# A change to a kernel

A Trainium2 kernel in raw Bass. Each change is traced through the code before it is run; then its result is given, and at the end why.

## The kernel

This version passes the check below. Parts that the changes do not touch are left out, as marked.

~~~python
from contextlib import ExitStack
import concourse.bass as bass
from concourse import mybir
F32 = mybir.dt.float32
I32 = mybir.dt.int32
U32 = mybir.dt.uint32
BF16 = mybir.dt.bfloat16
ALU = mybir.AluOpType
ACT = mybir.ActivationFunctionType
AX = mybir.AxisListType
P = 128
R = 125
J = 4
C = R * J
D = 256
DB = D // P
# ... lines 17 to 20 left out
def wide(row, j=J):
    return row.unsqueeze(1).broadcast_to([row.shape[0], j, row.shape[1]])
def wait(e, s, value):
    e.wait_ge(s, value)
    e.nop(nofuse=True)
def transposes(e, K, out, rows, blocks, width=P):
# ... lines 27 to 33 left out
        mm = e.matmul(out, w[:, k, m * P:(m + 1) * P], xT[:, k, :],
                      start=first and k == 0, stop=last and k == blocks - 1)
# ... lines 36 to 50 left out
def agg_rows(e, out, aggT, ident):
    for j in range(J):
        for k in range(DB):
            mm = e.transpose(out[0:R, j, k * P:(k + 1) * P], aggT[:, k, j * R:(j + 1) * R], ident[:, :])
    return mm
# ... lines 56 to 94 left out
def scopes(nc, ctx, name):
    def sb(n, s, d=F32):
        return ctx.enter_context(nc.sbuf_tensor(f"{name}_{n}", s, d))
    def ps(n, s, d=F32):
        return ctx.enter_context(nc.psum_tensor(f"{name}_{n}", s, d))
# ... lines 100 to 109 left out
def load_constants(nc, K, A):
# ... lines 111 to 125 left out
        K[n] = sb(n, [P, m.shape[0] // P, m.shape[1]])
    for n, m in cols.items():
        K[n] = sb(n, [P, m.shape[0] // P])
    for n, m in rows.items():
        K[n] = sb(n, [R, m.shape[0]])
    K["ident"] = sb("ident", [P, P])
    K["mhalf"] = sb("mhalf", [R, J])
    with ExitStack() as ctx:
        sem = scopes(nc, ctx, "const")[2]
        s_w, s_i0, s_i1 = sem("s_w"), sem("s_i0"), sem("s_i1")
        block = ctx.enter_context(nc.Block())
        @block.sync
        def _(e):
# ... lines 139 to 143 left out
            for n, m in rows.items():
                e.dma_start(K[n][:, :], m.unsqueeze(0).broadcast_to([R, m.shape[0]])).then_inc(s_w, 16)
            e.wait_ge(s_w, 16 * (len(mats) + len(cols) + len(rows)))
        @block.gpsimd
        def _(e):
            e.memset(K["mhalf"][:, :], -0.5)
            e.memset(K["ident"][:, :], 0.0).then_inc(s_i0, 1)
# ... lines 151 to 153 left out
def dense(nc, K, A, N, riding):
    chunks = N // C
    RING = 2
    with ExitStack() as ctx:
        sb, ps, sem = scopes(nc, ctx, "dense")
# ... lines 159 to 169 left out
        LF, LB, LO = (ln_buffers(sb, sem, n) for n in ("front", "back", "last"))
# ... lines 171 to 227 left out
        def pe_group(e, c, part, g):
            groups = back1 if part == 1 else back2
            w, xin, nb, m, _, _, _ = groups[g]
# ... lines 231 to 233 left out
            for k in range(nb):
                if first:
                    e.wait_ge(s_ev, at - nb + k + 1 + RING)
# ... lines 237 to 342 left out
        def _(e):
            def front_0(c):
                e.drain()
                e.wait_ge(s_skip, c + 1)
                e.tensor_tensor(u[:, :, :], pGr[0:R, :, :], wide(K["bskip"][:, :]), ALU.add).then_inc(s_u, 1)
# ... lines 348 to 373 left out
            def back_2_bias(c):
                e.drain()
                e.wait_ge(s_z, c + 1)
                e.tensor_tensor(z[:, :, :], pO[0:R, :, :], wide(K["b3"][:, :]), ALU.add).then_inc(s_za, 1)
# ... lines 378 to 406 left out
        def _(e):
            e.sem_inc(s_st, 1)
            def front_0(c):
                e.drain()
                e.wait_ge(s_x, 16 * c + 16)
                e.tensor_tensor(xb[:, :, :], xr[:, :, :], wide(K["beta0"][:, :]), ALU.add).then_inc(s_xb0, 1)
# ... lines 413 to 415 left out
                e.tensor_tensor(v[:, :, :], x1[:, :, :], wide(K["bias1"][:, :]), ALU.add).then_inc(s_y, 1)
                e.tensor_tensor(xb[:, :, :], x1[:, :, :], wide(K["beta1"][:, :]), ALU.add).then_inc(s_xb1, 1)
            def front_1(c):
# ... lines 419 to 423 left out
                e.tensor_tensor(t3[:, :, :], x2[:, :, :], wide(K["b_out"][:, :]), ALU.add).then_inc(s_tb, 1)
# ... lines 425 to 444 left out
def load_segments(nc, K, name, S, i, seg):
    with ExitStack() as ctx:
# ... lines 447 to 450 left out
        def _(e):
            e.dma_start(seg[:], S["seg"][i:i + 1, :].broadcast_to([P, K["E"] + 1])).then_inc(s_ld, 16)
            e.wait_ge(s_ld, 16)
def prepare(nc, K, A, S):
    E, N = K["E"], K["N"]
# ... lines 456 to 459 left out
    def stages(ctx):
        sb, ps, sem = scopes(nc, ctx, "prep")
# ... lines 462 to 572 left out
        def segments(e, t, part):
# ... lines 574 to 580 left out
            if part == 2:
                e.drain()
                counts = keyI[0:2, :].bitcast(F32)
                e.tensor_tensor_scan(counts, first[0:2, 0:E], one[0:2, 0:1].broadcast_to([2, E]), 0.0,
                                     ALU.mult, ALU.add).then_inc(s_cnt, 1)
                e.drain()
        def turn_rows(e, t, part):
            if part == 0:
                e.wait_ge(s_cnt, 1)
                e.dma_start(S["seg"], first[0:2, :]).then_inc(s_line, 16)
# ... lines 591 to 688 left out
                e.tensor_tensor(K["norm3"][:], dinv[0][:], dinv[1][:], ALU.mult)
# ... lines 690 to 711 left out
def att_weights(nc, K, A):
    with ExitStack() as ctx:
        sb, ps, sem = scopes(nc, ctx, "att")
# ... lines 715 to 727 left out
        def _(e):
            e.wait_ge(s_ld, 64)
            for n, out in (("src", K["WAs"]), ("dst", K["WAd"])):
                e.drain()
                e.tensor_tensor(prod[:], K["W"][:, :, :], att[n][:].unsqueeze(1).broadcast_to([P, DB, D]), ALU.mult)
# ... lines 733 to 735 left out
            e.tensor_tensor(prod[0:64, 0, :], We[:], att["edge"][0:64, :], ALU.mult)
# ... lines 737 to 739 left out
        def _(e):
# ... lines 741 to 744 left out
            for t, w in ((K["rep0"], 64), (K["rep1"], 32)):
                e.memset(t[:], 1.0)
                keep(t[:], 0, [[1, D]], -w)
                keep(t[:], w - 1, [[-1, D]], w)
# ... lines 749 to 751 left out
LANES = 2
def pipeline(e, base, pairs, load, rest, head=None):
    load(base)
    with e.Fori(base, base + pairs - 1) as i:
        if head:
            head(i)
        load(i + 1)
        rest(i)
# ... lines 760 to 765 stand in the diff
def gather(e, table, idx, idxb, buf, n, s_idx, t, s_row):
    e.tensor_copy(idxb[:], idx[:, bass.ds(n * J, J)]).then_inc(s_idx, 1)
    wait(e, s_idx, t)
    for j in range(J):
        e.indirect_dma_start(buf[:, j, :], None, table, bass.IndirectOffsetOnAxis(ap=idxb[:, j:j + 1], axis=0))\
            .then_inc(s_row, 16)
def edge_scan(e, seg, n, src, agg, carry, blocks):
    for k in range(blocks):
        e.tensor_tensor_scan(agg[:, k, :], seg[:, bass.ds(n * C, C)], src[:, k, 0:C], carry[:, k:k + 1],
                             ALU.mult, ALU.add)
    e.drain()
    return e.tensor_copy(carry[:, 0:blocks], agg[:, :, C - 1])
def times_columns(e, rows, col, n, width):
    return e.tensor_tensor(rows[:], rows[:], col[:, bass.ds(n * J, J)].unsqueeze(2).broadcast_to([R, J, width]),
                           ALU.mult)
def value_chunk(S, n):
    return S["V"][bass.ds(n, 1)].rearrange("o p k c -> p (o k) c")
def lane_scopes(nc, ctx, name):
    sb, ps, sem = scopes(nc, ctx, name)
    lanes = range(LANES)
    return ((lambda n, s, d=F32: [sb(f"{n}{u}", s, d) for u in lanes]),
            (lambda n, s, d=F32: [ps(f"{n}{u}", s, d) for u in lanes]),
            (lambda n: [sem(f"{n}{u}") for u in lanes]), sb, sem)
def scores0(nc, K, A, S, alpha):
    with ExitStack() as ctx:
        sb, ps, sem, _, _ = lane_scopes(nc, ctx, "sc0")
        ms, ow = sb("ms", [R, J, D]), sb("ow", [R, J, D])
        idxm, idxo = sb("idxm", [R, J], U32), sb("idxo", [R, J], U32)
        msT, owT, qT, vT, prod = (sb(n, [P, DB, C]) for n in ("msT", "owT", "qT", "vT", "prod"))
        pA, pB = ps("pA", [P, DB, 512]), ps("pB", [P, DB, 512])
# ... lines 796 to 799 left out
        pairs = K["E"] // C // LANES
        lanes = range(LANES)
        @block.sync
        def _(e):
            with e.Fori(0, pairs) as i:
                for u in lanes:
                    wait(e, s_vc[u], i + 1)
                    e.dma_start(value_chunk(S, i * LANES + u), vT[u][:]).then_inc(s_st[u], 16)
# ... lines 808 to 821 left out
        def _(e):
            for u in lanes:
                e.sem_inc(s_alc[u], 1)
            with e.Fori(0, pairs) as i:
                for u in lanes:
# ... lines 827 to 830 left out
                    transposes(e, K, pB[u], ow[u], DB).then_inc(s_T[u], 1)
# ... lines 832 to 870 left out
        def _(e):
            with e.Fori(0, pairs) as i:
# ... lines 873 to 880 left out
                for u in lanes:
                    wait(e, s_al[u], i + 1)
                    e.tensor_scalar(alpha[0:4, bass.ds((i * LANES + u) * C, C)], pB[u][0:4, 0, 0:C], 0.125, None,
                                    ALU.mult).then_inc(s_alc[u], 1)
def scores1(nc, K, A, S, alpha, adst):
    with ExitStack() as ctx:
        sb, ps, sem, _, _ = lane_scopes(nc, ctx, "sc1")
        ms, ow, ea = sb("ms", [R, J, D]), sb("ow", [R, J, D]), sb("ea", [R, J, 64])
        idxm, idxe = sb("idxm", [R, J], U32), sb("idxe", [R, J], U32)
        msT, owT, vT = (sb(n, [P, DB, C]) for n in ("msT", "owT", "vT"))
        eaT = sb("eaT", [64, C])
        pA, pB = ps("pA", [P, DB, 512]), ps("pB", [P, DB, 512])
        s_im, s_ie, s_rm, s_re, s_lin, s_T, s_Tc, s_To, s_Toc, s_al, s_v, s_vc, s_alc, s_st = (
            sem(n) for n in ("s_im", "s_ie", "s_rm", "s_re", "s_lin", "s_T", "s_Tc", "s_To", "s_Toc", "s_al",
                             "s_v", "s_vc", "s_alc", "s_st"))
        block = ctx.enter_context(nc.Block())
        pairs = K["E"] // C // LANES
        lanes = range(LANES)
        @block.sync
        def _(e):
            def load(i):
                for u in lanes:
                    before(e, s_To[u], i)
                    e.dma_start(ow[u][:], rows_of(S["X1"], i * LANES + u)).then_inc(s_lin[u], 16)
            def store(i):
                for u in lanes:
                    wait(e, s_vc[u], i + 1)
                    e.dma_start(value_chunk(S, i * LANES + u), vT[u][:]).then_inc(s_st[u], 16)
# ... lines 909 to 923 left out
        def _(e):
            for u in lanes:
                e.sem_inc(s_alc[u], 1)
            with e.Fori(0, pairs) as i:
# ... lines 928 to 933 left out
                for u in lanes:
                    e.wait_ge(s_lin[u], i * 16 + 16)
                    e.wait_ge(s_Tc[u], i + 1)
                    transposes(e, K, pB[u], ow[u], DB).then_inc(s_To[u], 1)
# ... lines 938 to 951 left out
        def _(e):
            with e.Fori(0, pairs) as i:
# ... lines 954 to 960 left out
                for u in lanes:
                    e.wait_ge(s_v[u], i + 1)
                    e.wait_ge(s_st[u], i * 16 + 1)
                    e.activation(vT[u][:], pA[u][:, :, 0:C], ACT.Copy).then_inc(s_vc[u], 1)
# ... lines 965 to 972 left out
def softmax(nc, K, name, H, seg, alpha, adst):
    E = K["E"]
    with ExitStack() as ctx:
        sb, ps, sem = scopes(nc, ctx, name)
# ... lines 977 to 979 left out
        al, fr, mm, sg = alpha[0:H, :], far[0:H, :], m[0:H, :], seg[0:H, :]
# ... lines 981 to 1016 left out
def layer0_rows(nc, K, A, S, seg, attn):
    with ExitStack() as ctx:
        sb, ps, sem, sb1, sem1 = lane_scopes(nc, ctx, "l0")
        ow, xb, y, v, x1 = (sb(n, [R, J, D]) for n in ("ow", "xb", "y", "v", "x1"))
        idxb = sb("idxb", [R, J], U32)
        owT, vT, agg = (sb(n, [P, DB, C]) for n in ("owT", "vT", "agg"))
        carry = sb1("carry", [P, DB])
        pT, pE = ps("pT", [P, DB, 512]), ps("pE", [P, DB, 512])
        pR = [p[:, :, :].rearrange("p a (b d) -> p (a b) d", d=D) for p in pE]
        L = [ln_buffers(lambda n, s, u=u: sb1(f"{n}{u}", s), lambda n, u=u: sem1(f"{n}{u}"), "l0")
             for u in range(LANES)]
        s_idx, s_row, s_lin, s_T, s_Tc, s_ex, s_ag, s_r, s_u, s_g, s_xb, s_t, s_x1, s_st = (
            sem(n) for n in ("s_idx", "s_row", "s_lin", "s_T", "s_Tc", "s_ex", "s_ag", "s_r", "s_u",
                             "s_g", "s_xb", "s_t", "s_x1", "s_st"))
        block = ctx.enter_context(nc.Block())
        pairs = K["E"] // C // LANES
        lanes = range(LANES)
        parts = ((0, True), (pairs, False))
        @block.sync
        def _(e):
# ... lines 1037 to 1040 left out
            def load(i):
                for u in lanes:
                    before(e, s_ag[u], i)
                    e.dma_start(vT[u][:], value_chunk(S, i * LANES + u)).then_inc(s_lin[u], 16)
# ... lines 1045 to 1049 left out
        def _(e):
            for u in lanes:
                e.sem_inc(s_st[u], 1)
            for base, msg in parts:
# ... lines 1054 to 1059 left out
                def head(i):
                    for u in lanes:
                        wait(e, s_row[u], i * (16 * J) + 16 * J)
                        e.tensor_tensor(xb[u][:], ow[u][:], wide(K["beta0"][:, :]), ALU.add).then_inc(s_xb[u], 1)
                def rest(i):
                    for half in (1, 2):
                        for u in lanes:
                            ln_pool(e, K, L[u], 2 * i + half)
                pipeline(e, base, pairs, load, rest, head)
        @block.tensor
        def _(e):
            for base, msg in parts:
                with e.Fori(base, base + pairs) as i:
                    for u in lanes:
                        wait(e, s_u[u], i + 1)
                        if msg:
                            for m in range(DB):
                                mm = e.matmul(pE[u][:, m, 0:C], K["rep0"][:, m * P:(m + 1) * P],
                                              attn[0:4, bass.ds((i * LANES + u) * C, C)], start=True, stop=True)
                            mm.then_inc(s_ex[u], 1)
                        e.wait_ge(s_row[u], i * (16 * J) + 16 * J)
                        transposes(e, K, pT[u], ow[u], DB).then_inc(s_T[u], 1)
                    for u in lanes:
                        if msg:
                            e.wait_ge(s_ag[u], i + 1)
                        e.wait_ge(s_Tc[u], i + 1)
                        product_rows(e, pR[u], K["Wskip"], owT[u], DB, agg[u] if msg else None, K["ident"])\
                            .then_inc(s_r[u], 1)
        @block.scalar
        def _(e):
            with e.Fori(0, 2 * pairs) as i:
                for u in lanes:
                    e.wait_ge(s_T[u], i + 1)
                    e.activation(owT[u][:], pT[u][:, :, 0:C], ACT.Copy).then_inc(s_Tc[u], 1)
                for u in lanes:
                    e.wait_ge(s_u[u], i + 2)
                    e.activation(v[u][:], y[u][:], ACT.Gelu).then_inc(s_g[u], 1)
        @block.vector
        def _(e):
            e.memset(carry[:], 0.0)
# ... lines 1100 to 1115 stand in the diff
                            .then_inc(s_u[u], 1)
# ... lines 1117 to 1122 stand in the diff
                    for u in lanes:
                        e.wait_ge(s_t[u], i + 1)
                        ln_stats(e, L[u], 2 * i + 2, y[u])
# ... lines 1126 to 1131 stand in the diff
        x1, xb, y, v, x2, h = (sb(n, [R, J, D]) for n in ("x1", "xb", "y", "v", "x2", "h"))
# ... lines 1133 to 1140 stand in the diff
        s_lin, s_v, s_ex, s_ag, s_r, s_y, s_xb, s_ya, s_t, s_x2, s_T, s_Tc, s_h, s_hc, s_st, s_sth = (
            sem(n) for n in ("s_lin", "s_v", "s_ex", "s_ag", "s_r", "s_y", "s_xb", "s_ya", "s_t", "s_x2",
                             "s_T", "s_Tc", "s_h", "s_hc", "s_st", "s_sth"))
        block = ctx.enter_context(nc.Block())
        pairs = K["E"] // C // LANES
        lanes = range(LANES)
        parts = ((0, True), (pairs, False))
        @block.sync
        def _(e):
            e.dma_start(b_in[:], A["L2_gnn_b_in"].unsqueeze(0).broadcast_to([R, D])).then_inc(s_b, 16)
            for base, msg in parts:
                def load(i):
                    for u in lanes:
                        before(e, s_xb[u], i)
                        e.dma_start(x1[u][:], rows_of(S["X1"], i * LANES + u)).then_inc(s_lin[u], 16)
                        if msg:
                            before(e, s_ag[u], i)
                            e.dma_start(vT[u][:], value_chunk(S, i * LANES + u)).then_inc(s_v[u], 16)
                def store(i):
# ... lines 1160 to 1162 left out
                    for u in lanes:
                        wait(e, s_hc[u], i + 2)
                        e.dma_start(rows_of(S["H"][0], i * LANES + u), h[u][:]).then_inc(s_sth[u], 16)
                pipeline(e, base, pairs, load, store)
            for u in lanes:
                e.wait_ge(s_st[u], 32 * pairs + 1)
                e.wait_ge(s_sth[u], 32 * pairs + 1)
        @block.gpsimd
        def _(e):
            for u in lanes:
                e.sem_inc(s_st[u], 1)
                e.sem_inc(s_sth[u], 1)
            with e.Fori(0, 2 * pairs) as i:
                e.drain()
                for u in lanes:
                    wait(e, s_lin[u], i * 16 + 16)
                    e.tensor_tensor(y[u][:], x1[u][:], wide(K["bias1"][:, :]), ALU.add).then_inc(s_y[u], 1)
                for u in lanes:
                    e.tensor_tensor(xb[u][:], x1[u][:], wide(K["beta1"][:, :]), ALU.add).then_inc(s_xb[u], 1)
                for half in (1, 2):
                    for u in lanes:
                        ln_pool(e, K, L[u], 2 * i + half)
        @block.tensor
        def _(e):
# ... lines 1187 to 1206 stand in the diff
        def _(e):
            with e.Fori(0, 2 * pairs) as i:
                for u in lanes:
                    e.wait_ge(s_T[u], i + 1)
                    e.activation(x2T[u][:], pT[u][:, :, 0:C], ACT.Copy).then_inc(s_Tc[u], 1)
        @block.vector
        def _(e):
            e.memset(carry[:], 0.0)
# ... lines 1215 to 1239 stand in the diff
                    for u in lanes:
                        e.wait_ge(s_t[u], i + 1)
                        ln_stats(e, L[u], 2 * i + 2, v[u])
# ... lines 1243 to 1252 stand in the diff
        sb, ps, sem, sb1, sem1 = lane_scopes(nc, ctx, f"l2{l}")
        ow, ms, h, x2, y, x3 = (sb(n, [R, J, D]) for n in ("ow", "ms", "h", "x2", "y", "x3"))
        bias = sb1("bias", [R, D])
        idxm, idxo = sb("idxm", [R, J], U32), sb("idxo", [R, J], U32)
        owT, agg, hT = (sb(n, [P, DB, C]) for n in ("owT", "agg", "hT"))
        carry = sb1("carry", [P, DB])
        pT, pM = ps("pT", [P, DB, 512]), ps("pM", [P, DB, 512])
        pR = [p[:, :, :].rearrange("p a (b d) -> p (a b) d", d=D) for p in pM]
# ... lines 1261 to 1263 left out
        s_im, s_io, s_own, s_ownG, s_x2, s_x2G, s_msg, s_w, s_T, s_M, s_Tc, s_ag, s_r = (
            sem(n) for n in ("s_im", "s_io", "s_own", "s_ownG", "s_x2", "s_x2G", "s_msg", "s_w", "s_T", "s_M",
                             "s_Tc", "s_ag", "s_r"))
        s_b1, s_h, s_hTc, s_o, s_ob, s_x3, s_st = (
            sem(n) for n in ("s_b1", "s_h", "s_hTc", "s_o", "s_ob", "s_x3", "s_st"))
        block = ctx.enter_context(nc.Block())
        pairs = K["E"] // C // LANES
        lanes = range(LANES)
        parts = ((0, False), (pairs, True))
# ... lines 1273 to 1281 left out
        def _(e):
            e.dma_start(bias[:], A["L2_gnn_b_hid"][l].unsqueeze(0).broadcast_to([R, D])).then_inc(s_b, 16)
            for base, msg in parts:
                def load(i):
                    for u in lanes:
                        n = i * LANES + u
                        if not (msg and l == 0):
                            before(e, s_T[u], i)
                            e.dma_start(ow[u][:], rows_of(S["H"][l], n)).then_inc(s_own[u], 16)
# ... lines 1291 to 1293 left out
                def store(i):
                    for u in lanes:
# ... lines 1296 to 1299 left out
                        else:
                            wait(e, s_h[u], i + 1)
# ... lines 1302 to 1306 left out
        def _(e):
            for u in lanes:
                e.sem_inc(s_st[u], 1)
            for base, msg in parts:
# ... lines 1311 to 1330 left out
                def rest(i):
                    if tail:
                        for u in lanes:
                            ln_pool(e, K, L[u], i + 1)
                pipeline(e, base, pairs, load, rest, head)
        @block.tensor
        def _(e):
            for base, msg in parts:
                with e.Fori(base, base + pairs) as i:
                    for u in lanes:
                        there(e, i, msg and l == 0, s_own[u], s_ownG[u])
                        transposes(e, K, pT[u], ow[u], DB).then_inc(s_T[u], 1)
                    if msg:
                        for u in lanes:
                            wait(e, s_w[u], i - base + 1)
                            wait(e, s_free[u], i + 1)
                            transposes(e, K, pM[u], ms[u], DB).then_inc(s_M[u], 1)
                    for u in lanes:
                        if msg:
                            wait(e, s_ag[u], i - base + 1)
# ... lines 1351 to 1353 left out
                        if tail:
# ... lines 1355 to 1358 left out
                            mm.then_inc(s_r[u], 1)
                            continue
                        terms = [(owT[u], Wself)] + ([(agg[u], Wagg)] if msg else [])
                        for j in range(J):
                            for a, (xT, w) in enumerate(terms):
                                for k in range(DB):
                                    mm = e.matmul(pR[u][0:R, j, :], xT[:, k, j * R:(j + 1) * R], w[:, k, :],
                                                  start=a == 0 and k == 0,
                                                  stop=a == len(terms) - 1 and k == DB - 1)
                        mm.then_inc(s_r[u], 1)
                    if tail:
                        for u in lanes:
                            e.wait_ge(s_hTc[u], i + 1)
                            product_rows(e, pR[u], K["W_out"], hT[u], DB).then_inc(s_o[u], 1)
        @block.scalar
        def _(e):
            with e.Fori(0, 2 * pairs) as i:
                for u in lanes:
                    e.wait_ge(s_T[u], i + 1)
                    e.activation(owT[u][:], pT[u][:, :, 0:C], ACT.Copy).then_inc(s_Tc[u], 1)
                for u in lanes:
                    if tail:
                        e.wait_ge(s_r[u], i + 1)
                        for m in range(DB):
                            a = e.activation(hT[u][:, m, :], pM[u][:, m, 0:C], ACT.Relu,
                                             bias=K["b_hid2"][:, m:m + 1])
                        a.then_inc(s_hTc[u], 1)
                    else:
                        e.wait_ge(s_st[u], i * 16 + 1)
                        e.wait_ge(s_b1[u], i + 2)
                        e.activation(h[u][:], y[u][:], ACT.Relu).then_inc(s_h[u], 1)
        @block.vector
        def _(e):
            e.memset(carry[:], 0.0)
            for u in lanes:
                e.sem_inc(s_b1[u], 1)
# ... lines 1395 to 1411 stand in the diff
                            e.tensor_tensor(y[u][:], pR[u][0:R, :, :], wide(bias[:, :]), ALU.add)\
                                .then_inc(s_b1[u], 1)
                    if tail:
                        for u in lanes:
                            wait(e, s_x2b[u], i + 1)
                            wait(e, s_o[u], i + 1)
                            e.tensor_tensor(y[u][:], pR[u][0:R, :, :], x2[u][:], ALU.add).then_inc(s_ob[u], 1)
# ... lines 1419 to 1430 stand in the diff
        w_in = [D, 2 * D, D][l]
        w_out = [2 * D, 2 * D, D][l]
        nb = w_in // P
        ow, ms = sb("ow", [R, J, w_in]), sb("ms", [R, J, w_in])
        y = sb("y", [R, J, w_out]) if l != 1 else None
        z = sb("z", [R, J, D]) if l else None
        x3 = sb("x3", [R, J, D]) if l == 2 else None
        bias = sb1("bias", [R, w_out])
        idxm, idxo, idxr = (sb(n, [R, J], U32) for n in ("idxm", "idxo", "idxr"))
        agg, tT = sb("agg", [P, nb, C]), sb("tT", [P, nb, C])
        gT = sb("gT", [P, 2 * DB, C]) if l == 1 else None
        carry = sb1("carry", [P, nb])
        pQ = ps("pQ", [P, 4, 512])
        pZ = [p[:, 2:4, :].rearrange("p a (b d) -> p (a b) d", d=D) for p in pQ]
# ... lines 1445 to 1447 left out
        s_im, s_io, s_ir, s_own, s_ownG, s_x3, s_x3G, s_msg, s_wo, s_wm, s_M, s_To, s_ag, s_tT = (
            sem(n) for n in ("s_im", "s_io", "s_ir", "s_own", "s_ownG", "s_x3", "s_x3G", "s_msg", "s_wo",
                             "s_wm", "s_M", "s_To", "s_ag", "s_tT"))
        s_r, s_b1, s_g, s_gT, s_z, s_zc, s_xa, s_st, s_sc, s_out = (
            sem(n) for n in ("s_r", "s_b1", "s_g", "s_gT", "s_z", "s_zc", "s_xa", "s_st", "s_sc",
                             "s_out"))
        block = ctx.enter_context(nc.Block())
        pairs = K["E"] // C // LANES
        lanes = range(LANES)
        parts = ((0, True), (pairs, False))
        src = [S["X3"], S["G"], S["Z"]][l]
        vec = [A["L3_gnn_b1"], A["L3_gnn_b2"], A["L3_gnn_b3"]][l]
        G = 16 * J
        s_free = s_zc if l == 1 else s_b1
        def there(e, i, gathered, s_line, s_gather, skipped):
            if gathered:
                wait(e, s_gather, i * G + G)
            else:
                wait(e, s_line, (i - skipped) * 16 + 16)
        def own_there(e, i, u, msg):
            there(e, i, l == 0 and msg, s_own[u], s_ownG[u], pairs if l == 0 else 0)
        @block.sync
        def _(e):
            e.dma_start(bias[:], vec.unsqueeze(0).broadcast_to([R, w_out])).then_inc(s_b, 16)
            for base, msg in parts:
                def load(i):
                    for u in lanes:
                        n = i * LANES + u
                        if not (msg and l == 0):
# ... lines 1477 to 1480 left out
                            e.dma_start(ow[u][:], rows_of(src, n)).then_inc(s_own[u], 16)
# ... lines 1482 to 1484 left out
                def store(i):
                    for u in lanes:
                        n = i * LANES + u
                        if l == 0:
                            wait(e, s_g[u], i + 1)
                            e.dma_start(rows_of(S["G"], n), y[u][:]).then_inc(s_st[u], 16)
# ... lines 1491 to 1494 left out
            for u in lanes:
                if l < 2:
                    e.wait_ge(s_st[u], 32 * pairs + 1)
                else:
                    e.wait_ge(s_sc[u], 2 * pairs * G)
        @block.gpsimd
        def _(e):
            for u in lanes:
                e.sem_inc(s_st[u], 1)
            for base, msg in parts:
# ... lines 1505 to 1518 left out
                def rest(i):
                    if l < 2:
                        return
                    for u in lanes:
                        col = K["outA"] if msg else K["outB"]
                        e.tensor_copy(idxr[u][:], col[:, bass.ds(((i - base) * LANES + u) * J, J)])\
                            .then_inc(s_ir[u], 1)
                        ln_pool(e, K, L[u], i + 1)
                    for u in lanes:
                        wait(e, s_ir[u], i + 1)
                        wait(e, s_out[u], i + 1)
                        for j in range(J):
                            e.indirect_dma_start(A["out"],
                                                 bass.IndirectOffsetOnAxis(ap=idxr[u][:, j:j + 1], axis=0),
                                                 z[u][:, j, :], None, bounds_check=K["N"] - 1, oob_is_err=False)\
                                .then_inc(s_sc[u], 16)
                    for u in lanes:
                        wait(e, s_sc[u], i * G + G)
                pipeline(e, base, pairs, load, rest)
        @block.tensor
        def _(e):
            for base, msg in parts:
                with e.Fori(base, base + pairs) as i:
                    if msg:
                        for u in lanes:
                            wait(e, s_free[u], i + 1)
                            wait(e, s_wm[u], i + 1)
                            transposes(e, K, pQ[u], ms[u], nb).then_inc(s_M[u], 1)
                    if l == 2:
                        if msg:
                            for u in lanes:
                                wait(e, s_ag[u], i + 1)
                                agg_rows(e, pZ[u], agg[u], K["ident"]).then_inc(s_r[u], 1)
                    else:
                        for u in lanes:
                            if msg:
                                wait(e, s_ag[u], i + 1)
                                wait(e, s_wo[u], i + 1)
# ... lines 1557 to 1559 left out
                            transposes(e, K, pQ[u], ow[u], nb).then_inc(s_To[u], 1)
                        w = K["W1"] if l == 0 else K["W2"]
                        for u in lanes:
                            e.wait_ge(s_tT[u], i + 1)
                            if l == 1:
                                for m in range(2 * DB):
                                    mm = product_T(e, pQ[u][:, m, 0:C], w, m, tT[u], nb)
                                mm.then_inc(s_r[u], 1)
                                continue
                            for j in range(J):
                                for k in range(nb):
                                    mm = e.matmul(pQ[u][0:R, j, :], tT[u][:, k, j * R:(j + 1) * R], w[:, k, :],
                                                  start=k == 0, stop=k == nb - 1)
                            mm.then_inc(s_r[u], 1)
# ... lines 1574 to 1578 left out
        def _(e):
            with e.Fori(0, 2 * pairs) as i:
                for u in lanes:
                    if l == 1:
                        e.wait_ge(s_r[u], i + 1)
                        for m in range(2 * DB):
                            a = e.activation(gT[u][:, m, :], pQ[u][:, m, 0:C], ACT.Relu, bias=K["b2"][:, m:m + 1])
                        a.then_inc(s_gT[u], 1)
                    else:
                        e.wait_ge(s_b1[u], i + 2)
                        e.activation(y[u][:], y[u][:], ACT.Relu).then_inc(s_g[u], 1)
        @block.vector
        def _(e):
            e.memset(carry[:], 0.0)
            for u in lanes:
                e.sem_inc(s_b1[u], 1)
# ... lines 1595 to 1612 stand in the diff
                            if msg:
                                e.tensor_tensor(tT[u][:], pQ[u][:, 0:nb, 0:C], agg[u][:], ALU.add)\
                                    .then_inc(s_tT[u], 1)
                            else:
                                e.tensor_copy(tT[u][:], pQ[u][:, 0:nb, 0:C]).then_inc(s_tT[u], 1)
                        for u in lanes:
                            if l == 1:
                                continue
                            wait(e, s_st[u], i * 16 + 1)
                            wait(e, s_r[u], i + 1)
                            e.tensor_tensor(y[u][:], pQ[u][0:R, :, :],
                                            bias[:, :].unsqueeze(1).broadcast_to([R, J, w_out]), ALU.add)\
                                .then_inc(s_b1[u], 1)
                        if l == 1:
                            for u in lanes:
# ... lines 1628 to 1633 stand in the diff
                                wait(e, s_r[u], i + 1)
                                e.tensor_tensor(ow[u][:], ow[u][:], pZ[u][0:R, :, :], ALU.add)
                                e.drain()
                            else:
                                own_there(e, i, u, msg)
                            e.tensor_tensor(y[u][:], ow[u][:], wide(bias[:, :]), ALU.add).then_inc(s_b1[u], 1)
                        for u in lanes:
                            wait(e, s_g[u], i + 1)
                            there(e, i, msg, s_x3[u], s_x3G[u], pairs)
                            e.tensor_tensor(y[u][:], y[u][:], x3[u][:], ALU.add).then_inc(s_xa[u], 1)
# ... lines 1644 to 1651 stand in the diff
    E = A["src"].shape[0]
    K["N"], K["E"] = N, E
    def scratch(name, shape, d=F32):
        return nc.dram_tensor(name, shape, d, kind="Internal").ap()
    S = dict(
        edges=[scratch(f"edges{i}", [E, 4], I32) for i in range(2)],
        seg=scratch("seg", [2, E + 1]), cnt=scratch("cnt", [2, E]),
        nodes=scratch("nodes", [2 * N, 2]),
        V=scratch("V", [E // C, P, DB, C]),
        X1=scratch("X1", [2 * E, D]), X2=scratch("X2", [2 * E, D]), X3=scratch("X3", [2 * E, D]),
        H=[scratch(f"H{i}", [2 * E, D]) for i in range(3)],
        G=scratch("G", [2 * E, 2 * D]), Z=scratch("Z", [2 * E, D]))
    with ExitStack() as ctx:
# ... lines 1665 to 1671 left out
        for n in ("inv2", "norm3", "self3"):
            K[n] = K["sb"](n, [R, TILES])
        K["WAs"], K["WAd"], K["WAe"] = K["sb"]("WAs", [P, DB, 8]), K["sb"]("WAd", [P, DB, 8]), K["sb"]("WAe", [64, 8])
        K["rep0"], K["rep1"], K["sum0"] = K["sb"]("rep0", [4, D]), K["sb"]("rep1", [8, D]), K["sb"]("sum0", [P, DB, 4])
# ... lines 1676 to 1678 left out
        with ExitStack() as c2:
            sb = scopes(nc, c2, "attn")[0]
            seg, alpha = sb("seg", [P, E + 1]), sb("alpha", [8, E])
            load_segments(nc, K, "seg_a", S, 0, seg)
# ... lines 1683 to 1690 left out
        with ExitStack() as c2:
            seg = scopes(nc, c2, "l2s")[0]("seg", [P, E + 1])
# ... lines 1693 to 1695 left out
        with ExitStack() as c2:
            seg = scopes(nc, c2, "l3s")[0]("seg", [P, E + 1])
# ... lines 1698 to 1722 left out
~~~

## The check

Each version is built for the chip and then run in the instruction-level simulator with its race detector on. The run must end, and the outputs must be finite and agree with the reference within bounds. A version can fail by a data race, a semaphore race, a deadlock, NaN or inf, wrong values, a read of memory that it has not written, or a refusal by the build. The simulator fills memory that was never written with NaN and refuses most reads of bytes that still belong to an earlier tile. The race detector takes semaphore waits and drains, with what follows from them, as order. Queue order serves between TensorE's matmuls and transposes, except in the row-tile case below; on another engine it does not order a compute instruction's write after an earlier compute instruction's read, whatever the distance. It also counts as data races, when nothing orders them, two engines on one PSUM bank and 32-partition quadrant, reads included; two matmuls from different row tiles of one tiling mode into one bank and quadrant; and two Pool instructions in which different Q7 cores both read or both write the same 16 partitions, the cores being counted from each operand's start partition. A wait on an engine's compute instruction covers its earlier compute instructions. Most reads of SBUF or PSUM bytes last written under another tensor's name are refused, padding included.

## Change 1, to the kernel above

~~~diff
--- before.py
+++ after.py
@@ -760,6 +760,15 @@
     if head:
         head(base + pairs - 1)
     rest(base + pairs - 1)
+def with_next(e, base, pairs, msg, front, rest):
+    if not msg:
+        with e.Fori(base, base + pairs) as i:
+            rest(i, lambda: None)
+        return
+    front(base)
+    with e.Fori(base, base + pairs - 1) as i:
+        rest(i, lambda: front(i + 1))
+    rest(base + pairs - 1, lambda: None)
 def before(e, s, i):
     if not isinstance(i, int) or i > 0:
         wait(e, s, i)
@@ -1100,16 +1109,17 @@
             for u in lanes:
                 e.sem_inc(s_u[u], 1)
             for base, msg in parts:
-                with e.Fori(base, base + pairs) as i:
+                def sums(i):
                     e.drain()
-                    if msg:
-                        for u in lanes:
-                            wait(e, s_ex[u], i + 1)
-                            e.wait_ge(s_lin[u], i * 16 + 16)
-                            e.tensor_tensor(vT[u][:], vT[u][:], pE[u][:, :, 0:C], ALU.mult)
-                            e.drain()
-                            edge_scan(e, seg, i * LANES + u, vT[u], agg[u], carry, DB).then_inc(s_ag[u], 1)
-                            e.drain()
+                    for u in lanes:
+                        wait(e, s_ex[u], i + 1)
+                        e.wait_ge(s_lin[u], i * 16 + 16)
+                        e.tensor_tensor(vT[u][:], vT[u][:], pE[u][:, :, 0:C], ALU.mult)
+                        e.drain()
+                        edge_scan(e, seg, i * LANES + u, vT[u], agg[u], carry, DB).then_inc(s_ag[u], 1)
+                        e.drain()
+                def rest(i, ahead):
+                    e.drain()
                     for u in lanes:
                         e.wait_ge(s_r[u], i + 1)
                         e.tensor_tensor(y[u][:], pR[u][0:R, :, :], wide(K["bskip"][:, :]), ALU.add)\
@@ -1117,6 +1127,7 @@
                     for u in lanes:
                         e.wait_ge(s_g[u], i + 1)
                         ln_stats(e, L[u], 2 * i + 1, v[u])
+                    ahead()
                     for u in lanes:
                         wait(e, s_xb[u], i + 1)
                         ln_affine(e, L[u], 2 * i + 1, v[u], K["gamma0"], xb[u], y[u]).then_inc(s_t[u], 1)
@@ -1126,6 +1137,7 @@
                     for u in lanes:
                         wait(e, s_st[u], i * 16 + 1)
                         ln_scale(e, L[u], 2 * i + 2, y[u], x1[u]).then_inc(s_x1[u], 1)
+                with_next(e, base, pairs, msg, sums, rest)
 def layer1_rows(nc, K, A, S, seg, attn):
     with ExitStack() as ctx:
         sb, ps, sem, sb1, sem1 = lane_scopes(nc, ctx, "l1")
@@ -1133,8 +1145,9 @@
         b_in = sb1("b_in", [R, D])
         x2T, vT, agg = (sb(n, [P, DB, C]) for n in ("x2T", "vT", "agg"))
         carry = sb1("carry", [P, DB])
-        pT, pE = ps("pT", [P, DB, 512]), ps("pE", [P, DB, 512])
-        pR = [p[:, :, :].rearrange("p a (b d) -> p (a b) d", d=D) for p in pE]
+        pT = ps("pT", [P, DB, 512])
+        pA = [p[:, :, :].rearrange("p a (b d) -> p (a b) d", d=D) for p in pT]
+        pR = ps("pR", [P, J, D])
         L = [ln_buffers(lambda n, s, u=u: sb1(f"{n}{u}", s), lambda n, u=u: sem1(f"{n}{u}"), "l1")
              for u in range(LANES)]
         s_b = sem1("s_b")
@@ -1187,20 +1200,20 @@
             for base, msg in parts:
                 with e.Fori(base, base + pairs) as i:
                     for u in lanes:
-                        wait(e, s_hc[u], i + 1)
                         if msg:
                             for m in range(DB):
-                                mm = e.matmul(pE[u][:, m, 0:C], K["rep1"][:, m * P:(m + 1) * P],
+                                mm = e.matmul(pT[u][:, m, 0:C], K["rep1"][:, m * P:(m + 1) * P],
                                               attn[0:8, bass.ds((i * LANES + u) * C, C)], start=True, stop=True)
                             mm.then_inc(s_ex[u], 1)
                     if msg:
                         for u in lanes:
                             wait(e, s_ag[u], i + 1)
-                            agg_rows(e, pR[u], agg[u], K["ident"]).then_inc(s_r[u], 1)
+                            agg_rows(e, pA[u], agg[u], K["ident"]).then_inc(s_r[u], 1)
                     for u in lanes:
                         e.wait_ge(s_x2[u], i + 1)
                         transposes(e, K, pT[u], x2[u], DB).then_inc(s_T[u], 1)
                     for u in lanes:
+                        wait(e, s_hc[u], i + 1)
                         e.wait_ge(s_Tc[u], i + 1)
                         product_rows(e, pR[u], K["W_in"], x2T[u], DB).then_inc(s_h[u], 1)
         @block.scalar
@@ -1215,25 +1228,33 @@
             for u in lanes:
                 e.sem_inc(s_hc[u], 1)
             e.wait_ge(s_b, 16)
-            for base, msg in parts:
-                with e.Fori(base, base + pairs) as i:
+            def hidden(i):
+                for u in lanes:
+                    wait(e, s_sth[u], i * 16 + 1)
+                    e.wait_ge(s_h[u], i + 1)
+                    e.tensor_tensor(h[u][:], pR[u][0:R, :, :], wide(b_in[:, :]), ALU.add).then_inc(s_hc[u], 1)
+            for base, count, msg in ((0, 1, True), (1, pairs - 1, True), (pairs, 1, False),
+                                     (pairs + 1, pairs - 1, False)):
+                with e.Fori(base, base + count) as i:
                     e.drain()
                     if msg:
                         for u in lanes:
                             wait(e, s_ex[u], i + 1)
                             e.wait_ge(s_v[u], i * 16 + 16)
-                            e.tensor_tensor(vT[u][:], vT[u][:], pE[u][:, :, 0:C], ALU.mult)
+                            e.tensor_tensor(vT[u][:], vT[u][:], pT[u][:, :, 0:C], ALU.mult)
                             e.drain()
                             edge_scan(e, seg, i * LANES + u, vT[u], agg[u], carry, DB).then_inc(s_ag[u], 1)
                             e.drain()
                         for u in lanes:
                             wait(e, s_r[u], i + 1)
                             e.wait_ge(s_y[u], i + 1)
-                            e.tensor_tensor(y[u][:], y[u][:], pR[u][0:R, :, :], ALU.add)
+                            e.tensor_tensor(y[u][:], y[u][:], pA[u][0:R, :, :], ALU.add)
                         e.drain()
                     for u in lanes:
                         wait(e, s_y[u], i + 1)
                         ln_stats(e, L[u], 2 * i + 1, y[u])
+                    if count > 1:
+                        hidden(i - 1)
                     for u in lanes:
                         wait(e, s_xb[u], i + 1)
                         ln_affine(e, L[u], 2 * i + 1, y[u], K["gamma1"], xb[u], v[u]).then_inc(s_t[u], 1)
@@ -1243,10 +1264,8 @@
                     for u in lanes:
                         wait(e, s_st[u], i * 16 + 1)
                         ln_scale(e, L[u], 2 * i + 2, v[u], x2[u]).then_inc(s_x2[u], 1)
-                    for u in lanes:
-                        wait(e, s_sth[u], i * 16 + 1)
-                        e.wait_ge(s_h[u], i + 1)
-                        e.tensor_tensor(h[u][:], pR[u][0:R, :, :], wide(b_in[:, :]), ALU.add).then_inc(s_hc[u], 1)
+                if count > 1:
+                    hidden(base + count - 1)
 def layer2_rows(nc, K, A, S, seg, l):
     tail = l == 2
     with ExitStack() as ctx:
@@ -1395,17 +1414,18 @@
                 e.sem_inc(s_ob[u], 1)
             e.wait_ge(s_b, 16)
             for base, msg in parts:
-                with e.Fori(base, base + pairs) as i:
+                def sums(i):
                     e.drain()
-                    if msg:
-                        for u in lanes:
-                            wait(e, s_msg[u], (i - base) * (16 * J) + 16 * J)
-                            times_columns(e, ms[u], K["inv2"], (i - base) * LANES + u, D).then_inc(s_w[u], 1)
-                        for u in lanes:
-                            wait(e, s_M[u], i - base + 1)
-                            edge_scan(e, seg, (i - base) * LANES + u, pM[u], agg[u], carry, DB)\
-                                .then_inc(s_ag[u], 1)
-                            e.drain()
+                    for u in lanes:
+                        wait(e, s_msg[u], (i - base) * (16 * J) + 16 * J)
+                        times_columns(e, ms[u], K["inv2"], (i - base) * LANES + u, D).then_inc(s_w[u], 1)
+                    for u in lanes:
+                        wait(e, s_M[u], i - base + 1)
+                        edge_scan(e, seg, (i - base) * LANES + u, pM[u], agg[u], carry, DB)\
+                            .then_inc(s_ag[u], 1)
+                        e.drain()
+                def rest(i, ahead):
+                    e.drain()
                     if not tail:
                         for u in lanes:
                             wait(e, s_r[u], i + 1)
@@ -1419,12 +1439,15 @@
                         for u in lanes:
                             wait(e, s_ob[u], i + 2)
                             ln_stats(e, L[u], i + 1, y[u])
+                        ahead()
                         for u in lanes:
                             wait(e, s_st[u], i * 16 + 1)
                             ln_scale(e, L[u], i + 1, y[u], x3[u]).then_inc(s_x3[u], 1)
                     else:
                         for u in lanes:
                             wait(e, s_h[u], i + 1)
+                        ahead()
+                with_next(e, base, pairs, msg, sums, rest)
 def layer3_rows(nc, K, A, S, seg, l):
     with ExitStack() as ctx:
         sb, ps, sem, sb1, sem1 = lane_scopes(nc, ctx, f"l3{l}")
@@ -1595,18 +1618,19 @@
                 e.sem_inc(s_zc[u], 1)
             e.wait_ge(s_b, 16)
             for base, msg in parts:
-                with e.Fori(base, base + pairs) as i:
+                def sums(i):
                     e.drain()
-                    if msg:
-                        for u in lanes:
-                            wait(e, s_msg[u], i * G + G)
-                            times_columns(e, ms[u], K["norm3"], i * LANES + u, w_in).then_inc(s_wm[u], 1)
-                            own_there(e, i, u, msg)
-                            times_columns(e, ow[u], K["self3"], i * LANES + u, w_in).then_inc(s_wo[u], 1)
-                        for u in lanes:
-                            wait(e, s_M[u], i + 1)
-                            edge_scan(e, seg, i * LANES + u, pQ[u], agg[u], carry, nb).then_inc(s_ag[u], 1)
-                            e.drain()
+                    for u in lanes:
+                        wait(e, s_msg[u], i * G + G)
+                        times_columns(e, ms[u], K["norm3"], i * LANES + u, w_in).then_inc(s_wm[u], 1)
+                        own_there(e, i, u, msg)
+                        times_columns(e, ow[u], K["self3"], i * LANES + u, w_in).then_inc(s_wo[u], 1)
+                    for u in lanes:
+                        wait(e, s_M[u], i + 1)
+                        edge_scan(e, seg, i * LANES + u, pQ[u], agg[u], carry, nb).then_inc(s_ag[u], 1)
+                        e.drain()
+                def rest(i, ahead):
+                    e.drain()
                     if l < 2:
                         for u in lanes:
                             wait(e, s_To[u], i + 1)
@@ -1628,6 +1652,7 @@
                                 wait(e, s_st[u], i * 16 + 1)
                                 wait(e, s_z[u], i + 1)
                                 e.tensor_copy(z[u][:], pZ[u][0:R, :, :]).then_inc(s_zc[u], 1)
+                        ahead()
                     else:
                         for u in lanes:
                             if msg:
@@ -1644,8 +1669,10 @@
                         for u in lanes:
                             wait(e, s_xa[u], i + 1)
                             ln_stats(e, L[u], i + 1, y[u])
+                        ahead()
                         for u in lanes:
                             ln_scale(e, L[u], i + 1, y[u], z[u]).then_inc(s_out[u], 1)
+                with_next(e, base, pairs, msg, sums, rest)
 def build(nc, A):
     K = {}
     N, _ = A["x"].shape
~~~

### Trace

1. Hunks in order.
- A helper `with_next(e, base, pairs, msg, front, rest)`: it calls `front(base)`, then in each trip `rest(i, ahead)` with `front(i + 1)` inside, then a last `rest`. Without `msg` it is a plain loop.
- layer0 Vector: the message sums become `sums(i)`, and `ahead()` stands after the first `ln_stats`. Touches pE/pR, vT, agg, carry, s_ex, s_lin, s_ag.
- layer1 PSUM: pE is gone; the rep1 products and the turned sums go into pT (view pA); pR is its own [P, J, D].
- layer1 Tensor: `wait(e, s_hc[u], i + 1)` moves to just before `product_rows`.
- layer1 Vector: `hidden(i)` runs one trip late, with four loops (0,1), (1,pairs-1), (pairs,1), (pairs+1,pairs-1).
- layer2 Vector: sums split off; `ahead()` after `ln_stats` (tail) or after the s_h wait.
- layer3 Vector: the same; `ahead()` at the end for l < 2, after `ln_stats` for l = 2.

2. Helper. With base 0 and pairs n: front(0); trips i = 0..n-2 run rest(i) around front(i+1); then rest(n-1). Each index 0..n-1 is summed once and in order, so the carry chain keeps its order. The closures over `base` are called inside the same `for base, msg` pass, so no late binding bites.

3. layer0, can `sums(i+1)` inside rest(i) hang? It waits s_ex ≥ i+2. Tensor trip i+1 begins with `wait(e, s_u[u], i + 1)`, which is s_u ≥ i+2 there. s_u starts at 1 and rest(i) adds one per lane before `ahead()`. For i=0: s_u=2, needed 2. Lane 1's rep0 stands behind lane 0's transposes, which need s_row[0] for trip i+1. Pool issues `load(i + 1)` before `rest(i)` in `pipeline`, so Pool is not stuck in `ln_pool` first. The gather's own guard is in a left-out line; everything of trip i on Tensor is finished by then, since rest(i) waited s_r ≥ i+1. s_lin ≥ 16(i+1)+16 needs the sync `load(i+1)`, guarded by s_ag ≥ i+1, met by sums(i); that load precedes store(i). No cycle appears in the printed lines.

4. layer0 memory. Does sums(i+1) overwrite agg while `product_rows` of trip i reads it? rest(i) waited `s_r[u], i + 1` first, so no. pE is rewritten by rep0(i+1) after s_u, that is after Vector's read of pR(i). `product_rows(i+1)` writes the same banks after s_ag ≥ i+2, posted after the multiply that read pE was drained. vT is reloaded after s_ag. Between `ln_stats` and `ln_affine` the sums touch neither v, y, xb nor L. sums opens with a drain and each lane ends with one; rest opens with another, so y written again after `ln_stats`/`ln_scale` reads is ordered.

5. layer1 space. pT: 2 lanes × 2×512×4 = 4096 bytes, two banks each. pR: 4×256×4 = 4096 bytes, two banks each. The total is eight banks, the same as before. Two rows j of 256 fill a bank exactly, so no 256-column output crosses a bank.

6. layer1 pT, now with three uses per trip. Is each write behind the previous reader?
- rep1(i) follows `e.wait_ge(s_Tc[u], i + 1)` of trip i-1, so the ScalarE copy of pT(i-1) is finished. Trip 0 has no reader.
- `agg_rows` into pA follows s_ag ≥ i+1; Vector's multiply reading pT was drained before the scan that posts it.
- `transposes` of x2 follows s_x2 ≥ i+1; Vector's `y + pA` precedes a drain and then s_x2.
Lane 1 lies in other banks. All three write under the name pT, with rep1 `start=True`. The add reads pA[0:R], just the rows `agg_rows` writes; ScalarE reads columns 0:C, which the transposes fill (4×125). The row-tile question between rep1 (8 rows) and full transposes is settled by the same semaphores.

7. layer1 pR and s_hc. s_hc starts at 1. Tensor trip 0 needs 1. Trip i needs i+1, so hidden(i-1) must be done. hidden(i-1) runs in Vector trip i after the first `ln_stats`, before s_x2(i), and waits s_h ≥ i, posted by `product_rows(i-1)`, which Tensor issues before rep1(i). For i=1: s_h ≥ 1, then s_hc=2, Tensor trip 1 needs 2. The moved wait leaves pR covered, and only pR needs it.

8. Does the late `hidden` drop an ordering for x2? `ln_scale` writes x2(i); Tensor's transposes(i-1) read x2. hidden(i-1) stands before that write in trip i and waits s_h ≥ i, behind those transposes on Tensor. Trip pairs has no hidden in the loop, but `hidden(base + count - 1)` = hidden(pairs-1) ran just before. x2T is rewritten after s_T(i+1), behind `product_rows(i-1)` on Tensor.

9. Sync queue in layer1: load(0), load(1), store(0), load(2), store(1)… store(0) waits s_hc ≥ 2, hidden(0), in Vector trip 1, which needs only load(1). Trip 2 needs load(2), issued after store(0). hidden(1) waits s_sth ≥ 17: the H store of trip 0. At the boundary, load(pairs) comes after store(pairs-1), which needs hidden(pairs-1); the code flushes that before trip pairs. That is why the first trip of the second part is separate. The x2 store of trip i does not wait for hidden(i), as the following lines loop over the lanes again for s_hc; its own lines are left out. At the end, hidden(2·pairs-1) gives the last store its s_hc.

10. Question: `if count > 1` skips hidden for count = 1. With pairs = 2 the second loop has count 1, and hidden(0) would never run. pairs is E/1000 and E is not printed; with pairs ≥ 3 the four loops cover hidden 0..pairs-1 and pairs..2·pairs-1 once each. This stays a small residual risk.

11. layer2. For l < 2, `ahead()` is the end of the trip, so the order is the old one plus a drain. Tail: sums(i+1) follows s_ob(i). Tensor trip i+1 needs ow, s_w and `s_free`; its definition is left out, but pM's last reader, the `y` add posting s_ob, is already past. agg(i) was read before s_o, which Vector waited for. Pool's load(i+1) precedes its rest(i), so the gather of ms is issued before `ln_pool`. y is held untouched until `ln_scale`.

12. layer3. l < 2: the old order. l = 2: sums(i+1) waits s_msg (Pool load(i+1), ahead of rest(i)) and ow's line. ow(i)'s last read is the add that posts s_b1, before `ahead()`; the guard of that load is left out. Tensor's s_free = s_b1 needs i+2, present. pZ(i) was read before s_b1; agg(i) before s_r. Pool rest(i) waits s_out, which follows sums(i+1), whose gathers are already issued. `rest`'s opening drain orders `times_columns` on ow before `ow + pZ`. z is written only after `ln_pool(i+1)`, behind Pool's s_sc wait of the previous trip.

13. Weighing. The riskiest new access is pT's triple use in layer1; it closes on `e.wait_ge(s_Tc[u], i + 1)`, s_ag and s_x2. The late hidden closes on s_h before the x2 write. Left are the unseen guards and pairs = 2. The forecast is a pass.

Verdict before the run: it passes the check (chance of passing: 86 in 100).

### Result

The version passed the check.

## Why change 1 passed

A near version deadlocked:

~~~text
DeadlockException: Deadlock detected!
simulate(): machine quiescent with 39 timeline(s) still parked — deadlock:
  core 0 I-12254: parked on SemWait { wait: SyncWait { sync_type: semaphore, id: 135, ant_name: Some("l1_s_hc0"), wait_mode: sem_ge_imm, wait_value: Some(6), wait_reg: None }, receive_overhead_ns: 0 }
  core 0 I-12359: parked on SemWait { wait: SyncWait { sync_type: semaphore, id: 109, ant_name: Some("l1_s_lin0"), wait_mode: sem_ge_reg, wait_value: None, wait_reg: Some("Pool_tmp_12356") }, receive_overhead_ns: 8 }
[cut]
~~~

From that version to this one:

~~~diff
--- before.py
+++ after.py
@@ -1234,5 +1234,6 @@
                     e.wait_ge(s_h[u], i + 1)
                     e.tensor_tensor(h[u][:], pR[u][0:R, :, :], wide(b_in[:, :]), ALU.add).then_inc(s_hc[u], 1)
-            for base, count, msg in ((0, 1, True), (1, pairs - 1, True), (pairs, pairs, False)):
+            for base, count, msg in ((0, 1, True), (1, pairs - 1, True), (pairs, 1, False),
+                                     (pairs + 1, pairs - 1, False)):
                 with e.Fori(base, base + count) as i:
                     e.drain()
@@ -1253,5 +1254,5 @@
                         wait(e, s_y[u], i + 1)
                         ln_stats(e, L[u], 2 * i + 1, y[u])
-                    if base > 0:
+                    if count > 1:
                         hidden(i - 1)
                     for u in lanes:
@@ -1264,5 +1265,6 @@
                         wait(e, s_st[u], i * 16 + 1)
                         ln_scale(e, L[u], 2 * i + 2, v[u], x2[u]).then_inc(s_x2[u], 1)
-            hidden(2 * pairs - 1)
+                if count > 1:
+                    hidden(base + count - 1)
 def layer2_rows(nc, K, A, S, seg, l):
     tail = l == 2
~~~

The weakest place is the delayed `hidden` in layer1 at the change of parts. Sync runs `pipeline(e, base, pairs, load, store)`: the first part ends with its last store, at index pairs-1, before the second part's `load(base)` with base = pairs. That store does `wait(e, s_hc[u], i + 2)`, so it needs hidden(pairs-1). Vector's trip pairs needs `load(pairs)`, since `wait(e, s_y[u], i + 1)` rests on Pool's add after s_lin. So hidden(pairs-1) must come before trip pairs. Here `hidden(base + count - 1)` after the second loop supplies it, and `(pairs, 1, False)` with `if count > 1` keeps trip pairs from repeating it.

The near version had `(pairs, pairs, False)` and `if base > 0: hidden(i - 1)`. hidden(pairs-1) then stood inside trip pairs, after the `ln_stats` that needs s_y. The message shows a wait on `l1_s_hc0` for 6 and a Pool wait on `l1_s_lin0`. That fits a cycle: store waits for hidden, Vector for Pool, Pool for the load behind the store. With i + 2 = 6 on Sync, likely i = 4 = pairs-1, so pairs = 5; the message names no engine for the first wait. The deciding rule, that a queue waits in order, is from the code and the message.

On a chip. No chip run of this version is shown, and a pass in the simulator leaves that open.

The trace in hindsight. Step 9 decided it: "the code flushes that before trip pairs" is the line the near version lacked. Step 10's doubt about pairs = 2 is settled likely by the wait value 6, which fits pairs = 5; the pass also speaks against an unrun hidden(0), since its store would wait for s_hc of 2. Steps 3, 9, 11 and 12 leaned on left-out lines: the gather's guard, the x2 store, `s_free`, and layer3's ow load. The pass shows no fault there in this run.

To carry over. When a consumer step is delayed by one loop trip, check at every boundary between loops that the delayed step runs before the next loop's first load, if that load queues behind a store waiting for the step.
